# Attention turn: the running-maximum scan is widened to two positions per edge, with new layouts for its operands and results

A Trainium2 kernel in raw Bass, reviewed for correctness before it was run.

## The reference

~~~python
import numpy as np
import jax
import jax.numpy as jnp
def _softmax(x, axis=-1):
    return jax.nn.softmax(x, axis=axis)
def _gelu(x):
    return jax.nn.gelu(x, approximate=True)
def _silu(x):
    return jax.nn.silu(x)
def _sigmoid(x):
    return jax.nn.sigmoid(x)
def _layernorm(x, axis=-1, eps=1e-05):
    m = jnp.mean(x, axis=axis, keepdims=True)
    v = jnp.var(x, axis=axis, keepdims=True)
    return (x - m) / jnp.sqrt(v + eps)
def _scatter_add(tgt, idx, src, axis=0):
    return tgt.at[idx].add(src)
def _segment_sum(src, seg, n):
    return jax.ops.segment_sum(src, seg, n)
kernel_name = 'mk_gnn_preln_d2_gnn_r16_6fbc54'
def setup_inputs(seed: int=0):
    np.random.seed(seed)
    _w = jnp.asarray
    def _rec_inputs():
        import jax
        import jax.numpy as jnp
        _gk = jax.random.key(seed)
        x = -0.000202 + 1 * jax.random.normal(jax.random.fold_in(_gk, 1), (6250, 64), jnp.float32)
        src = jax.random.randint(jax.random.fold_in(_gk, 2), (200000,), 0, 6250, jnp.int32)
        dst = jax.random.randint(jax.random.fold_in(_gk, 3), (200000,), 0, 6250, jnp.int32)
        _o = jnp.argsort(dst, stable=True)
        src = src[_o]
        dst = dst[_o]
        edge_attr_16 = 0.000312547 + 1.00004 * jax.random.normal(jax.random.fold_in(_gk, 11), (200000, 16), jnp.float32)
        return (x, src, dst, edge_attr_16)
    x, src, dst, edge_attr_16 = _rec_inputs()
    def _L0_gnn_setup():
        import jax, jax.numpy as jnp
        import numpy as np
        N = 6250
        E = 62500
        C = 64
        H = 4
        O = C // H
        NEG_SLOPE = 0.2
        def _gatv2_layer(x, src, dst, Wl, Wr, a, b):
            xl = (x @ Wl).reshape(N, H, O)
            xr = (x @ Wr).reshape(N, H, O)
            s = jax.nn.leaky_relu(xl[src] + xr[dst], NEG_SLOPE)
            e = jnp.einsum('eho,ho->eh', s, a)
            m = jax.ops.segment_max(e, dst, num_segments=N)
            ex = jnp.exp(e - m[dst])
            denom = jax.ops.segment_sum(ex, dst, num_segments=N)
            alpha = ex / (denom[dst] + 1e-16)
            out = jax.ops.segment_sum(xl[src] * alpha[:, :, None], dst, num_segments=N)
            return out.reshape(N, H * O) + b
        key = jax.random.key(seed)
        ks = jax.random.split(key, 14)
        x = jax.random.normal(ks[0], (N, C), dtype=jnp.float32)
        edge_index = jax.random.randint(ks[1], (2, E), 0, N, dtype=jnp.int64)
        s = 1.0 / np.sqrt(C)
        params = {}
        for l in range(3):
            params[f'Wl{l + 1}'] = jax.random.normal(ks[2 + 4 * l], (C, H * O), dtype=jnp.float32) * s
            params[f'Wr{l + 1}'] = jax.random.normal(ks[3 + 4 * l], (C, H * O), dtype=jnp.float32) * s
            params[f'a{l + 1}'] = jax.random.normal(ks[4 + 4 * l], (H, O), dtype=jnp.float32) * s
            params[f'b{l + 1}'] = jnp.zeros((H * O,), dtype=jnp.float32)
        return {'x': x, 'edge_index': edge_index, **params}
    _L0_gnn_all = _L0_gnn_setup()
    _L0_gnn_in = {k: v for k, v in _L0_gnn_all.items() if k in ('Wl1', 'Wr1', 'a1', 'b1', 'Wl2', 'Wr2', 'a2', 'b2', 'Wl3', 'Wr3', 'a3', 'b3')}
    del _L0_gnn_all
    def _L1_gnn_setup():
        import jax, jax.numpy as jnp
        import numpy as np
        N_NODES = 3125
        N_EDGES = 62500
        IN_SIZE = 64
        OUT_SIZE = 64
        EDGE_DIM = 16
        BN_EPS = 1e-05
        GIN_EPS = 0.0
        key = jax.random.key(seed)
        ks = jax.random.split(key, 10)
        s = 1.0 / np.sqrt(IN_SIZE)
        return {'x': jax.random.normal(ks[0], (N_NODES, IN_SIZE), dtype=jnp.float32), 'edge_index': jax.random.randint(ks[1], (2, N_EDGES), 0, N_NODES, dtype=jnp.int64), 'edge_attr': jax.random.normal(ks[2], (N_EDGES, EDGE_DIM), dtype=jnp.float32), 'W_edge': jax.random.uniform(ks[3], (IN_SIZE, EDGE_DIM), jnp.float32, -s, s), 'b_edge': jnp.zeros((IN_SIZE,), jnp.float32), 'W1': jax.random.uniform(ks[4], (OUT_SIZE, IN_SIZE), jnp.float32, -s, s), 'b1': jnp.zeros((OUT_SIZE,), jnp.float32), 'gamma': jnp.ones((OUT_SIZE,), jnp.float32), 'beta': jnp.zeros((OUT_SIZE,), jnp.float32), 'W2': jax.random.uniform(ks[5], (OUT_SIZE, OUT_SIZE), jnp.float32, -1.0 / np.sqrt(OUT_SIZE), 1.0 / np.sqrt(OUT_SIZE)), 'b2': jnp.zeros((OUT_SIZE,), jnp.float32)}
    _L1_gnn_all = _L1_gnn_setup()
    _L1_gnn_in = {k: v for k, v in _L1_gnn_all.items() if k in ('W_edge', 'b_edge', 'W1', 'b1', 'gamma', 'beta', 'W2', 'b2')}
    del _L1_gnn_all
    return {'x': x, 'src': src, 'dst': dst, 'edge_attr_16': edge_attr_16, 'L0_gnn_Wl1': _L0_gnn_in['Wl1'], 'L0_gnn_Wr1': _L0_gnn_in['Wr1'], 'L0_gnn_a1': _L0_gnn_in['a1'], 'L0_gnn_b1': _L0_gnn_in['b1'], 'L0_gnn_Wl2': _L0_gnn_in['Wl2'], 'L0_gnn_Wr2': _L0_gnn_in['Wr2'], 'L0_gnn_a2': _L0_gnn_in['a2'], 'L0_gnn_b2': _L0_gnn_in['b2'], 'L0_gnn_Wl3': _L0_gnn_in['Wl3'], 'L0_gnn_Wr3': _L0_gnn_in['Wr3'], 'L0_gnn_a3': _L0_gnn_in['a3'], 'L0_gnn_b3': _L0_gnn_in['b3'], 'L1_gnn_W_edge': _L1_gnn_in['W_edge'], 'L1_gnn_b_edge': _L1_gnn_in['b_edge'], 'L1_gnn_W1': _L1_gnn_in['W1'], 'L1_gnn_b1': _L1_gnn_in['b1'], 'L1_gnn_gamma': _L1_gnn_in['gamma'], 'L1_gnn_beta': _L1_gnn_in['beta'], 'L1_gnn_W2': _L1_gnn_in['W2'], 'L1_gnn_b2': _L1_gnn_in['b2']}
def reference(x, src, dst, edge_attr_16, L0_gnn_Wl1, L0_gnn_Wr1, L0_gnn_a1, L0_gnn_b1, L0_gnn_Wl2, L0_gnn_Wr2, L0_gnn_a2, L0_gnn_b2, L0_gnn_Wl3, L0_gnn_Wr3, L0_gnn_a3, L0_gnn_b3, L1_gnn_W_edge, L1_gnn_b_edge, L1_gnn_W1, L1_gnn_b1, L1_gnn_gamma, L1_gnn_beta, L1_gnn_W2, L1_gnn_b2):
    import jax
    import jax.numpy as jnp
    def _L0_gnn_ref(x, edge_index, Wl1, Wr1, a1, b1, Wl2, Wr2, a2, b2, Wl3, Wr3, a3, b3):
        import jax, jax.numpy as jnp
        import numpy as np
        N = 6250
        E = 62500
        C = 64
        H = 4
        O = C // H
        NEG_SLOPE = 0.2
        def _gatv2_layer(x, src, dst, Wl, Wr, a, b):
            xl = (x @ Wl).reshape(N, H, O)
            xr = (x @ Wr).reshape(N, H, O)
            s = jax.nn.leaky_relu(xl[src] + xr[dst], NEG_SLOPE)
            e = jnp.einsum('eho,ho->eh', s, a)
            m = jax.ops.segment_max(e, dst, num_segments=N)
            ex = jnp.exp(e - m[dst])
            denom = jax.ops.segment_sum(ex, dst, num_segments=N)
            alpha = ex / (denom[dst] + 1e-16)
            out = jax.ops.segment_sum(xl[src] * alpha[:, :, None], dst, num_segments=N)
            return out.reshape(N, H * O) + b
        src, dst = (edge_index[0], edge_index[1])
        h = jax.nn.relu(_gatv2_layer(x, src, dst, Wl1, Wr1, a1, b1))
        h = jax.nn.relu(_gatv2_layer(h, src, dst, Wl2, Wr2, a2, b2))
        h = _gatv2_layer(h, src, dst, Wl3, Wr3, a3, b3)
        return h
    def _L1_gnn_ref(x, edge_index, edge_attr, W_edge, b_edge, W1, b1, gamma, beta, W2, b2):
        import jax, jax.numpy as jnp
        import numpy as np
        N_NODES = 3125
        N_EDGES = 62500
        IN_SIZE = 64
        OUT_SIZE = 64
        EDGE_DIM = 16
        BN_EPS = 1e-05
        GIN_EPS = 0.0
        src = edge_index[0]
        dst = edge_index[1]
        ea = edge_attr @ W_edge.T + b_edge
        msg = jax.nn.relu(x[src] + ea)
        agg = jax.ops.segment_sum(msg, dst, num_segments=x.shape[0])
        h = (1.0 + GIN_EPS) * x + agg
        h = h @ W1.T + b1
        mean = jnp.mean(h, axis=0)
        var = jnp.var(h, axis=0)
        h = gamma * (h - mean) * jax.lax.rsqrt(var + BN_EPS) + beta
        h = jax.nn.relu(h)
        return h @ W2.T + b2
    edge_index = jnp.stack([src, dst])
    h = jnp.maximum(_layernorm(x, axis=-1), 0.0)
    x = x + _L0_gnn_ref(h, edge_index, L0_gnn_Wl1, L0_gnn_Wr1, L0_gnn_a1, L0_gnn_b1, L0_gnn_Wl2, L0_gnn_Wr2, L0_gnn_a2, L0_gnn_b2, L0_gnn_Wl3, L0_gnn_Wr3, L0_gnn_a3, L0_gnn_b3)
    h = jnp.maximum(_layernorm(x, axis=-1), 0.0)
    x = x + _L1_gnn_ref(h, edge_index, edge_attr_16, L1_gnn_W_edge, L1_gnn_b_edge, L1_gnn_W1, L1_gnn_b1, L1_gnn_gamma, L1_gnn_beta, L1_gnn_W2, L1_gnn_b2)
    return x
_drawn_inputs = setup_inputs
def setup_inputs(seed=0):
    import zlib
    import numpy as np
    out = dict(_drawn_inputs(seed))
    spreads = {'L0_gnn_b1': (0.0, 0.1),
     'L0_gnn_b2': (0.0, 0.1),
     'L0_gnn_b3': (0.0, 0.1),
     'L1_gnn_b_edge': (0.0, 0.1),
     'L1_gnn_b1': (0.0, 2.0),
     'L1_gnn_gamma': (1.0, 0.2),
     'L1_gnn_beta': (0.0, 0.1),
     'L1_gnn_b2': (0.0, 0.1)}
    factors = {'L0_gnn_Wr1': 200.0,
     'L0_gnn_a1': 2.777,
     'L0_gnn_Wr2': 200.0,
     'L0_gnn_a2': 64.0,
     'L0_gnn_Wr3': 200.0,
     'L0_gnn_a3': 200.0}
    for name, (base, spread) in spreads.items():
        noise = np.random.default_rng([zlib.crc32(name.encode()), seed]).standard_normal(out[name].shape)
        drawn = base * np.exp(spread * noise) if base else spread * noise
        out[name] = jnp.asarray(drawn.astype(out[name].dtype))
    for name, factor in factors.items():
        out[name] = (out[name] * factor).astype(out[name].dtype)
    return out
~~~

## The kernel before

This version passed the check below.

Parts that the change does not touch are left out, as marked.

~~~python
from contextlib import ExitStack
import numpy as np
import concourse.bass as bass
from concourse import mybir
ALU = mybir.AluOpType
ACT = mybir.ActivationFunctionType
AX = mybir.AxisListType
F32 = mybir.dt.float32
BF16 = mybir.dt.bfloat16
F32R = mybir.dt.float32r
I16 = mybir.dt.int16
I32 = mybir.dt.int32
P = 128
N, C, H, O = 6250, 64, 4, 16
E, KE = 200000, 16
LAYERS = 3
G = 16
J = 1568
TURNS = J // G
PAIRS = TURNS // 2
FETCHED = (4, 5)
PAIR = sum(FETCHED)
STEPS = TURNS + 2
STEP_PAIRS = PAIRS + 1
MOST = max(FETCHED)
SHARES = tuple(((0, n - 2), (n - 2, n)) for n in FETCHED)
SHARE_BANK = (0, MOST - 2)
GD = tuple(G - n for n in FETCHED)
AHEAD_AT = tuple(GD[0] - PAIR + k * FETCHED[0] for k in range(2))
EP = P * J
B = 49
NB = P * B
GB = 7
GROUPS = B // GB
EC = tuple(n * P for n in FETCHED)
HOT = tuple(GB * n for n in EC)
ECX, HOTX = max(EC), max(HOT)
PARTS = 2
BUILD_FIRST = 3
ROUND = 1.5 * 2.0 ** 23
G1 = G + 1
HO = O + 1
FO = 5
SUMS = (0, FO * 4, 36, 52, 68)
LIN_SUMS = (0, 22, 43, 64)
V = H * HO
TW = C + H
WW = TW + C
ROW = V + H
SR = 196
SROWS = EP // SR
ZERO_ROW = EP
NEG = -1.0e38
EPS = 1e-5
SLOPE = 0.2
LAST_PAD = N - (P - 1) * B
HALF_GB = GB // 2
COLS_G = (HALF_GB + 1) * P
LAST_GROUPS, LAST_REST = LAST_PAD // GB, LAST_PAD % GB
assert LAST_REST == 2 * HALF_GB
def build(nc, t):
    with ExitStack() as ctx:
        def sb(name, shape, dt=F32):
            return ctx.enter_context(nc.sbuf_tensor("sb_" + name, shape, dt))
        def sem(name):
            return ctx.enter_context(nc.semaphore(name))
        def two(name):
            return [sem(f"{name}{k}") for k in range(2)]
        xl_table = nc.dram_tensor("xl_table", (NB, TW), F32, kind="Internal").ap()
        xr_table = nc.dram_tensor("xr_table", (NB, C), F32, kind="Internal").ap()
        marks = nc.dram_tensor("marks", (EP + NB, C), F32, kind="Internal").ap()
        state_rows = nc.dram_tensor("state_rows", (EP + 1, ROW), F32, kind="Internal").ap()
        agg_rows = nc.dram_tensor("agg_rows", (EP + 1, C), F32, kind="Internal").ap()
        splitters = nc.dram_tensor("splitters", (SROWS,), I32, kind="Internal").ap()
        codes = nc.dram_tensor("codes", (STEPS, HOTX), I16, kind="Internal").ap()
        hots = nc.dram_tensor("hots", (STEPS, P, HOTX), BF16, kind="Internal").ap()
# ... lines 77 to 81 left out
        XR = sb("XR", [P, B, C])
# ... lines 83 to 89 left out
        with ExitStack() as early:
            hot_f = [early.enter_context(nc.sbuf_tensor(f"sb_hot_f{k}", [P, max(HOT[k], B * ROW)], F32)) for k in range(2)]
            wide = early.enter_context(nc.sbuf_tensor("sb_wide", [P, 2 * NB + 256], F32))
# ... lines 93 to 98 left out
        XL = hot_f[1][:, 0:B * TW].rearrange("p (b r) -> p b r", b=B)
# ... lines 100 to 149 left out
        ra = sb("ra", [P, 2, P])
        local = sb("local", [P, ROW])
        lane_no = sb("lane_no", [P, P])
        fix_part = sb("fix_part", [P, P])
        fix_block = sb("fix_block", [P, B])
        fix_mask = sb("fix_mask", [P, B])
        mm = sb("mm", [P, HO, H])
        mw = sb("mw", [P, 2, V])
        carry_in = sb("carry_in", [P, 2, V])
        idx = sb("idx", [P, 2, G], I32)
        xl = sb("xl", [P, 2, G, TW])
        mark = sb("mark", [P, 2, G, C])
        same_c = sb("same_c", [P, C, G])
        split_all = mark[:, 0].rearrange("p g c -> p (g c)").bitcast(I32)
        split_hit = mark[:, 1].rearrange("p g c -> p (g c)")
        xr_carry = sb("xr_carry", [P, C])
        neg_h = sb("neg_h", [P, H, G1])
        s = sb("s", [P, G, C])
        lr = sb("lr", [P, G, C])
        e_in = sb("e_in", [P, 2, H, G1])
        m_run = sb("m_run", [P, 2, H, G1])
        wf_arg = sb("wf_arg", [P, 2, H, G])
        v_in = sb("v_in", [P, V, G1])
        v_g = sb("v_g", [P, G, C])
        s_run = sb("s_run", [P, V, G1])
        turn_out = sb("turn_out", [P, 2, G, ROW])
        pe_src = s[0:STEPS].rearrange("p g c -> p (g c)")[:, 0:ECX].bitcast(I32)
        pe_tmp = lr[0:STEPS].rearrange("p g c -> p (g c)")[:, 0:ECX]
        out_flat = turn_out[:].rearrange("p k g r -> p (k g r)")
        src_r = out_flat[:, 0:3 * STEP_PAIRS * PAIR].rearrange("p (a n) -> p a n", a=3)
        pe_codes = [xl[0:STEPS, 1].rearrange("p g c -> p (g c)")[:, 0:3 * ECX // 2].bitcast(I16),
                    v_g[0:STEPS].rearrange("p g c -> p (g c)")[:, 0:3 * ECX // 2].bitcast(I16),
                    out_flat[0:STEPS, 3 * STEP_PAIRS * PAIR:3 * STEP_PAIRS * PAIR + ECX // 2].bitcast(I16)]
# ... lines 183 to 193 left out
        pG = ctx.enter_context(nc.psum_tensor("pG", [P, MOST, 512], F32))
        pT, pP = pG[:, 0:2, :], pG[:, 2:4, :]
        pB = ctx.enter_context(nc.psum_tensor("pB", [P, 1536], F32))
# ... lines 197 to 270 left out
        s_u, s_uc, s_sq, s_bnstd, s_bnp, s_y = (sem(n) for n in (
            "u_product", "u_copied", "u_squared", "bn_std_ready", "bn_params", "y_ready"))
        s_mean, s_total, s_fold = sem("mean_ready"), sem("totals_ready"), sem("halves_folded")
        s_o, s_final, s_result = sem("o_product"), sem("final_ready"), sem("result_out")
        def chain(eng, signal, base=0):
            count = [0]
            def done(ins):
                count[0] += 1
                ins.then_inc(signal, 1)
            def last():
                eng.wait_ge(signal, base + count[0])
            return done, last, count
        K_TURN, K_ENDS, K_NODE = 5, 10, 4 * GROUPS
        LAYER_ROWS = tuple(16 * (PAIRS * GD[k] - (PAIR, 0)[k]) for k in range(2))
        def rows_of(l, before, k):
            return l * LAYER_ROWS[k] + before * (16 * GD[k]) + 16 * (AHEAD_AT[0], GD[1])[k]
        block = ctx.enter_context(nc.Block())
        @block.sync
        def _(sp):
            sp.dma_start(dst_i, t["dst_edges"]).then_inc(s_dst, 16)
            sp.dma_start(dst_before_i, t["dst_before"]).then_inc(s_dst, 16)
            sp.dma_start(run_next[:, :], t["dst_next_run"]).then_inc(s_dst, 16)
            sp.dma_start(x[:].rearrange("p b c -> p (b c)"), t["x_nodes"].rearrange("(p b) c -> p (b c)", p=P)).then_inc(s_x, 16)
            sp.dma_start(ident[:, :], t["identity"]).then_inc(s_const, 16)
            sp.dma_start(node_no[:, :], t["node_no"]).then_inc(s_const, 16)
# ... lines 296 to 305 left out
            with sp.Fori(0, J * C // (B * C)) as i:
                sp.dma_start(marks_runs[:, bass.ds(i * (B * C), B * C)], zeros[:, 0:B * C]).then_inc(s_filled, 16)
            sp.dma_start(b_all[:, :], t["b_rows"].partition_broadcast(P)).then_inc(s_late, 16)
            for half in range(2):
# ... lines 310 to 331 left out
            def load_mark(turn, k):
                sp.dma_start(mark[:, k].rearrange("p g c -> p (g c)"),
                             marks_runs[:, bass.ds(turn * (G * C), G * C)]).then_inc(s_mark[k], 16)
            def load_attr(turn, k):
                sp.dma_start(attr[:, k, :], t["attr_t"][bass.ds(turn, 1)].rearrange("a p q -> (a p) q")).then_inc(s_attr[k], 16)
            def next_idx(l, before, turn, k):
                sp.wait_ge(s_xl[k], rows_of(l, before, k))
                sp.sem_inc(s_passed, 1)
                load_idx(turn, k)
            def load_idx(turn, k):
                sp.dma_start(idx[:, k, :], t["src_edges"][:, bass.ds(turn * G, G)]).then_inc(s_idx[k], 16)
            def load_hot(step, k):
                sp.dma_start(staged[k].rearrange("p m e -> p (m e)"),
                             hots[bass.ds(step, 1)].rearrange("a p e -> (a p) e")[:, 0:HOT[k]]).then_inc(s_hot_in[k], 16)
            def store_turn(turn_all, turn, k):
                sp.wait_ge(s_out, turn_all + 1)
                sp.sem_inc(s_passed, 1)
                sp.dma_start(state_runs[:, bass.ds(turn * (G * ROW), G * ROW)],
                             turn_out[:, k].rearrange("p g r -> p (g r)")).then_inc(s_stored[k], 16)
            def last_rows_copied(l):
                sp.wait_ge(s_last_out, l + 1)
# ... lines 353 to 364 left out
            def store_hot(step, k):
                sp.dma_start(hots[bass.ds(step, 1)].rearrange("a p e -> (a p) e")[:, 0:HOT[k]], staged[k].rearrange("p m e -> p (m e)")).then_inc(s_hot_out[k], 16)
            def load_code(stored, widened, step, k):
                sp.wait_ge(s_hot_out[k], stored * 16)
# ... lines 369 to 465 left out
        def _(pool):
# ... lines 467 to 477 left out
            pool.wait_ge(s_index, 1)
            def turn_gathers(use, k, blocks):
                pool.wait_ge(s_used[k], use)
                pool.wait_ge(s_idx[k], (use + 1) * 16)
# ... lines 482 to 524 left out
        def _(pe):
# ... lines 526 to 553 left out
            def attention_layer(l, first):
# ... lines 555 to 579 left out
                with pe.Fori(0, STEP_PAIRS) as i:
                    for k in range(2):
                        for q in range(2):
                            pe.wait_ge(s_wide[q], l * STEPS + 2 * i + (k + 1))
                            pe.sem_inc(s_passed, 1)
                            pe_gather(l * STEPS + 2 * i + k, q, k)
                pe.wait_ge(s_fin, l + 1)
                pe.sem_inc(s_passed, 1)
                pe.transpose(pT[0:V, 0, 0:P], fin_s[:, :], ident[:, :])
                pe.transpose(pT[0:V, 0, P:2 * P], fin_m[:].rearrange("p o h -> p (o h)"), ident[:, :]).then_inc(s_finT, 1)
                pe.wait_ge(s_rsc, l + 1)
                pe.sem_inc(s_passed, 1)
# ... lines 592 to 602 left out
            with pe.Fori(0, PAIRS) as i:
                for k in range(2):
# ... lines 605 to 618 left out
                    pe_gather(2 * i + (LAYERS * STEPS + k), 1, k, C)
            pe.wait_ge(s_fin, LAYERS + 1)
            pe.transpose(pT[0:C, 0, 0:P], fin_s[:, 0:C], ident[:, :]).then_inc(s_finT, 1)
            pe.wait_ge(s_rsc, LAYERS + 1)
# ... lines 623 to 655 left out
        def _(act):
            def copy(out, in_):
                return act.activation(out, in_, ACT.Copy)
            act.wait_ge(s_zero, 1)
# ... lines 660 to 668 left out
            def rows_copied(selected, used, q, k, n=TW, ahead=False):
                act.wait_ge(s_sel[q], selected)
                act.wait_ge(s_used[k], used)
                lo, hi, bank = share(k, q)
                buf, at = (0, AHEAD_AT[k]) if ahead else (k, GD[k])
                copy(xl[:, buf, at + lo:at + hi, 0:n], pG[:, bank:bank + hi - lo, 0:n]).then_inc(s_rows[q], 1)
            def turn_masks(i, k):
                copy(pick_turn[:, k, :, 0:FETCHED[k]], pick[:, :, bass.ds(i * PAIR + k * FETCHED[0], FETCHED[k])]).then_inc(s_mask, 1)
            def spread_same(scanned, turn):
                act.wait_ge(s_xr, scanned)
                copy(same_c[:, :, 1:G], same[:, bass.ds(turn, 1), 2:G1].to_broadcast([P, C, G - 1])).then_inc(s_same, 1)
            def spread_neg(turn):
                act.activation(neg_h[:, :, :], same[:, bass.ds(turn, 1), :].to_broadcast([P, H, G1]), ACT.Identity, bias=neg_col[:, 0:1], scale=-NEG).then_inc(s_e_carried, 1)
            def turn_marks(marked, k):
                act.wait_ge(s_mark[k], marked)
                copy(xr[:, :, 1:G].rearrange("p c g -> p g c"), mark[:, k, 1:G, :]).then_inc(s_xrin, 1)
            def widen(ready, filled, used, k, q, n=TW):
                act.wait_ge(ready[k], filled)
                act.sem_inc(s_passed, 1)
                act.wait_ge(s_pg[q], used)
                act.sem_inc(s_passed, 1)
                lo, hi, bank = share(k, q)
                copy(hot[k][:, :, lo * P:hi * P], staged[k][:, :, lo * P:hi * P]).then_inc(s_wide[q], 1)
            def widen_both(ready, filled, used, k, n=TW):
                for q in range(2):
# ... lines 694 to 696 left out
                if fresh:
                    widen(s_hot, i + (k + 3), used, 1 - k, 0)
                else:
                    widen(s_hot_in, (l * STEP_PAIRS + i) * 16 - (STEP_PAIRS - 3 - k) * 16, used, 1 - k, 0)
            def widen_second(l, i, k, fresh):
                used = l * STEPS + 2 * i + (k + 3)
                if fresh:
                    widen(s_hot, i + 3, used, k, 1)
                else:
                    widen(s_hot_in, (l * STEP_PAIRS + i) * 16 - (STEP_PAIRS - 3) * 16, used, k, 1)
            def hand_out_max(stored, k):
                act.wait_ge(s_stored[k], stored)
                copy(turn_out[:, k, :, V:ROW], m_run[:, k, :, 1:G1].rearrange("p h g -> p g h"))
            def hand_out_part(parts_done, k, lo, hi):
                act.wait_ge(s_first_sums, parts_done)
                return copy(turn_out[:, k, :, lo:hi], s_run[:, lo:hi, 1:G1].rearrange("p v g -> p g v"))
            def hand_out(all_done, k):
                act.wait_ge(s_sums, all_done)
                copy(turn_out[:, k, :, 0:V], s_run[:, :, 1:G1].rearrange("p v g -> p g v")).then_inc(s_out, 1)
            def hand_out_linear(all_done, stored, turn, k):
                act.wait_ge(s_sums, all_done)
                act.wait_ge(s_stored[k], stored)
                rows = turn_out[:, k].rearrange("p g r -> p (g r)")[:, 0:G * C]
                copy(rows.rearrange("p (g c) -> p g c", g=G), lin_run[:, :, 1:G1].rearrange("p c g -> p g c")).then_inc(s_out, 1)
                act.wait_ge(s_out, all_done)
                act.dma_start(agg_runs[:, bass.ds(turn * (G * C), G * C)], rows).then_inc(s_stored[k], 16)
            def sums_factors():
                act.activation(v_denom, wf_arg[:, 0], ACT.Exp)
                return act.activation(f_part[:, :, :, 1:G1], wf_arg[:, 1].unsqueeze(1).to_broadcast([P, FO, H, G]), ACT.Exp)
            def sums_carry():
                copy(v_in[:, :, 0:1], s_run[:, :, G:G1])
            def attention_turn(l, i, k, fresh=False, ahead=3):
                use = l * PAIRS + i
# ... lines 730 to 733 left out
                if not last:
                    act.wait_ge(s_added, turn_all + 1)
                    copy(xr_carry[:, :].unsqueeze(2), xr[:, :, G - 1:G]).then_inc(s_xr_carried, 1)
                act.wait_ge(s_args, turn_all + 1)
                act.activation(w_last if last else w_turn, wf_arg[:, 0], ACT.Exp).then_inc(s_w, 1)
                if last:
                    sums_factors().then_inc(s_f, 1)
                    act.wait_ge(s_f, turn_all + 1)
                    act.sem_inc(s_v, 1)
                    hand_out_max(use * 16, k)
                    for part in range(3):
                        ins = hand_out_part(l * 3 + (part + 1), k, SUMS[part], SUMS[part + 1])
                    ins.then_inc(s_out, 1)
                else:
                    act.wait_ge(s_xr_carried, l * (TURNS - 1) + turn + 1)
                    act.sem_inc(s_passed, 1)
                    turn_marks((use + k + 1) * 16, 1 - k)
                    act.wait_ge(s_used[k], use + 1)
                    sums_factors().then_inc(s_f, 1)
                    rows_copied(selected, use + k, 0, 1 - k)
                    copy(v_turn[:, 0:C, :].rearrange("p c g -> p g c"), v_g[:].rearrange("p g (h o) -> p g o h", h=H)).then_inc(s_v, 1)
                    copy(e_in[:, 0, :, 0:1], m_run[:, k, :, G:G1])
                    spread_neg(turn + 1)
                    if ahead >= 2:
                        widen_second(l, i, k, fresh)
                        spread_same(turn_all + 2, turn + 2)
                        turn_masks(i + 2, k)
                    rows_copied(selected, use + k, 1, 1 - k)
                if not last:
                    act.wait_ge(s_sums, turn_all + 1)
                    sums_carry()
                    hand_out_max(use * 16, k)
                    hand_out(turn_all + 1, k)
                if ahead >= 3:
                    widen_first(l, i, k, fresh)
            def attention_layer(l, fresh):
                for g in range(GROUPS):
                    act.wait_ge(s_hT, l * GROUPS + (g + 1))
                    copy(hT[:, 0:4, :], pT[0:C, 0, :].rearrange("p (i q) -> p i q", i=4))
                    copy(hT[:, 4:GB, :], pT[0:C, 1, 0:3 * P].rearrange("p (i q) -> p i q", i=3)).then_inc(s_hTc, 1)
                    act.wait_ge(s_pp, l * GROUPS + (g + 1))
                    for lo, both in ((0, pG[:, 2, 0:3 * WW]), (3, pG[:, 3, 0:3 * WW]), (6, pB[:, 0:WW])):
# ... lines 776 to 827 left out
            def low_part(g):
                act.wait_ge(s_left, g + 1)
                copy(xl_part[1][:, g * GB * TW:(g + 1) * GB * TW], left).then_inc(s_parts, 1)
            for g in range(GROUPS):
                sl = slice(g * GB, (g + 1) * GB)
# ... lines 833 to 841 left out
                act.wait_ge(s_gin, g + 1)
                copy(xl_part[0][:, g * GB * TW:(g + 1) * GB * TW], XL[:, sl, :].rearrange("p b c -> p (b c)")).then_inc(s_high, 1)
            low_part(GROUPS - 1)
            def linear_carry(turn):
                copy(same_part.rearrange("p (c g) -> p c g", g=G1), same[:, bass.ds(turn, 1), :].to_broadcast([P, LIN_SUMS[1], G1]))
                copy(v_lin[:, :, 0:1], lin_run[:, :, G:G1]).then_inc(s_same, 1)
            def relu_rows(turn, turn_all):
                act.wait_ge(s_sums, turn_all)
# ... lines 850 to 895 left out
            def squares(g):
                act.wait_ge(s_mean, 2)
                act.wait_ge(s_uc, g + 1)
                sl = slice(g * COLS_G, (g + 1) * COLS_G)
                act.activation(zT[:, sl], uT[:, sl], ACT.Square, bias=bn[:, 2:3]).then_inc(s_sq, 1)
            for g in range(GROUPS):
                act.wait_ge(s_zT, g + 1)
                copy(z4[:, g, 0:HALF_GB, :].rearrange("c j q -> c (j q)"), pT[:, 0, 0:HALF_GB * P])
                copy(z4[0:C, g, HALF_GB, :], pT[0:C, 0, HALF_GB * P:COLS_G]).then_inc(s_zTc, 1)
                if g:
                    squares(g - 1)
                act.wait_ge(s_u, g + 1)
                act.activation(uT[:, g * COLS_G:(g + 1) * COLS_G], pP[:, 0, :], ACT.Identity, bias=cols[:, 0:1]).then_inc(s_uc, 1)
            squares(GROUPS - 1)
            act.wait_ge(s_bnstd, 1)
            act.activation(bn[:, 5:6], bn[:, 4:5], ACT.Sqrt).then_inc(s_bnstd, 1)
            act.wait_ge(s_bnp, 1)
            for g in range(GROUPS):
                sl = slice(g * COLS_G, (g + 1) * COLS_G)
                act.activation(zT[:, sl], uT[:, sl], ACT.Relu, bias=bn[:, 8:9], scale=bn[:, 7:8]).then_inc(s_y, 1)
        @block.vector
        def _(dve):
            tt, ts, cp, red = dve.tensor_tensor, dve.tensor_scalar, dve.tensor_copy, dve.tensor_reduce
            def over(ap, n):
                return ap.unsqueeze(len(ap.shape)).to_broadcast(list(ap.shape) + [n])
            def blocks(ap, n):
                return ap.unsqueeze(1).to_broadcast([P, n] + list(ap.shape[1:]))
            done, last, steps = chain(dve, s_pro)
            def layernorm(dst, src, std_before, done, last):
                done(red(stat[:, 0, :], src, AX.X, ALU.add)); last()
                done(ts(stat[:, 0, :], stat[:, 0, :], 1.0 / C, None, ALU.mult)); last()
                centred = XL[:, :, 0:C]
                done(tt(centred, src, over(stat[:, 0, :], C), ALU.subtract)); last()
                done(tt(dst, centred, centred, ALU.mult)); last()
                done(red(stat[:, 1, :], dst, AX.X, ALU.add)); last()
                ts(stat[:, 1, :], stat[:, 1, :], 1.0 / C, EPS, ALU.mult, ALU.add).then_inc(s_std, 1)
                dve.wait_ge(s_std, std_before + 2)
                done(dve.reciprocal(stat[:, 3, :], stat[:, 2, :])); last()
                return dve.scalar_tensor_tensor(out=dst, in0=centred, scalar=0.0, in1=over(stat[:, 3, :], C),
                                                op0=ALU.max, op1=ALU.mult)
            dve.memset(node_rows, 0.0).then_inc(s_zero, 1)
            dve.memset(w1_pair[:], 0.0)
            dve.memset(w2_pair[:], 0.0)
            dve.memset(w_blk[:], 0.0).then_inc(s_wblk0, 1)
            dve.memset(group_sum[:], 0.0)
            dve.memset(group_sq[:], 0.0)
            dve.memset(f_flat, 0.0)
            dve.memset(same_c[:, :, 0:1], 0.0)
            dve.memset(same[:, :, 0:1], 0.0)
            dve.memset(neg_col[:, :], NEG)
            dve.memset(rs[:], 0.0)
            dve.memset(rm[:], NEG)
            dve.memset(floor_all[:, 0:LAYERS - 1], 0.0)
            dve.memset(floor_all[:, LAYERS - 1:LAYERS], -3.0e38)
            dve.memset(next_lane[:], 0.0)
            dve.wait_ge(s_dst, 48)
            cp(split_s[:, :], dst_i.rearrange("p (k r) -> p k r", r=SR)[:, :, SR - 1]).then_inc(s_split, 1)
            grid = "p (n g) -> p n g"
            done(tt(same[:, :, 1:G1], dst_i.rearrange(grid, g=G), dst_before_i.rearrange(grid, g=G), ALU.is_equal)); last()
            cp(run_first[:, :], dst_i[:, 0:1])
            cp(run_f[:, 0:1], dst_i[:, 0:1])
            cp(run_f[:, 1:2], dst_before_i[:, 0:1])
            cp(run_f[:, 2:3], dst_i[:, J - 1:J])
            done(cp(run_f[:, 3:4], run_next[:, 0:1])); last()
            cp(cont_in[:, 0, :], run_f[:, 1:2].to_broadcast([P, P]))
            cp(cont_in[:, 1, :], run_f[:, 2:3].to_broadcast([P, P])).then_inc(s_contT, 1)
            done(tt(split_hit[:, 0:SROWS], dst_i[:, 0:SROWS], run_f[:, 0:1].to_broadcast([P, SROWS]), ALU.is_equal)); last()
            done(red(run_f[:, 4:5], split_hit[:, 0:SROWS], AX.X, ALU.add)); last()
            rest = J - SROWS
            done(tt(split_hit[:, 0:rest], dst_i[:, SROWS:J], run_f[:, 0:1].to_broadcast([P, rest]), ALU.is_equal)); last()
            done(red(run_f[:, 5:6], split_hit[:, 0:rest], AX.X, ALU.add)); last()
            dve.wait_ge(s_const, 80)
# ... lines 968 to 979 left out
            done(tt(cont[:, :], cont[:, :], pT[:, 0, P:2 * P], ALU.is_equal)); last()
            ts(cont_neg[:, :], cont[:, :], -NEG, NEG, ALU.mult, ALU.add).then_inc(s_contT, 1)
            dve.wait_ge(s_src, 32)
            for n_i, tmp, out in ((pe_src, pe_tmp, None), (pe_src_r, src_r_flat, src_r_flat)):
# ... lines 984 to 1010 left out
            for g in range(GROUPS):
# ... lines 1012 to 1015 left out
                done(ts(part, part, float(SROWS - 1), None, ALU.min)); last()
                cp(search_row[:, g * GB:(g + 1) * GB], part).then_inc(s_srow, 1)
                if g >= 2:
                    count_searched(g - 2)
# ... lines 1020 to 1073 left out
            def cut_parts(g, base):
# ... lines 1075 to 1078 left out
                done(tt(left, src, xl_part[0][:, sl].bitcast(F32), ALU.subtract)); last()
                cp(xl_part[1][:, sl], left).then_inc(s_parts, 1)
            def begin_xr(turn_all, turn, k, carried):
                dve.wait_ge(s_xrin, turn_all + 1)
# ... lines 1083 to 1086 left out
            def scan_xr(turn_all):
                dve.wait_ge(s_xr_begun, turn_all + 1)
                dve.wait_ge(s_same, turn_all + 1)
                xr_flat = xr.rearrange(flat3)
                dve.tensor_tensor_scan(xr_flat, same_c[:].rearrange(flat3), xr_flat, 0.0, ALU.mult, ALU.add).then_inc(s_xr, 1)
            def scan_sums(factors, lo, hi):
                return dve.tensor_tensor_scan(s_run[:, lo:hi, :].rearrange(flat3), factors[:, 0:(hi - lo) * G1],
# ... lines 1094 to 1099 left out
            def attention_turn(l, i, k, last=False, build=False):
                use = l * PAIRS + i
                turn = 2 * i + k
                turn_all = l * TURNS + 2 * i + k
                step_all = l * STEPS + 2 * i + (k + 2)
                done, steps_done, steps = chain(dve, s_turn, turn_all * K_TURN)
                dve.wait_ge(s_xr, turn_all + 1)
                for q in range(2):
                    dve.wait_ge(s_rows[q], step_all + 1)
                dve.wait_ge(s_xl[k], rows_of(l, i, k))
                tt(s[:], xl[:, k, :, 0:C], xr.rearrange("p c g -> p g c"), ALU.add).then_inc(s_added, 1)
                dve.wait_ge(s_added, turn_all + 1)
                done(dve.scalar_tensor_tensor(out=lr[:], in0=s[:], scalar=0.0, in1=blocks(a_turn, G), op0=ALU.max, op1=ALU.mult)); steps_done()
                e_turn = e_in[:, 0, :, 1:G1]
                done(red(e_turn.rearrange("p h g -> p g h"), lr[:].rearrange("p g (h o) -> p g h o", h=H), AX.X, ALU.add)); steps_done()
                done(tt(e_turn, e_turn, xl[:, k, :, C:TW].rearrange("p g h -> p h g"), ALU.add)); steps_done()
                dve.wait_ge(s_e_carried, turn_all + 1)
                done(dve.tensor_tensor_scan(m_run[:, k].rearrange(flat3), neg_h[:].rearrange(flat3), e_in[:, 0].rearrange(flat3),
                                            0.0, ALU.add, ALU.max)); steps_done()
                done(tt(e_in[:, 1, :, 1:G1], m_run[:, k, :, 0:G], neg_h[:, :, 1:G1], ALU.add)); steps_done()
                tt(wf_arg[:], e_in[:, :, :, 1:G1], blocks(m_run[:, k, :, 1:G1], 2), ALU.subtract).then_inc(s_args, 1)
                xl_heads = xl[:, k, :, 0:C].rearrange("p g (h o) -> p g h o", h=H)
                weights = over((w_last if last else w_turn).rearrange("p h g -> p g h"), O)
                if last:
                    dve.wait_ge(s_w, turn_all + 1)
                    dve.wait_ge(s_v, turn_all)
                    tt(v_heads, xl_heads, weights, ALU.mult).then_inc(s_used[k], 1)
                    dve.wait_ge(s_used[k], use + 1)
                    dve.wait_ge(s_f, turn_all + 1)
                    dve.wait_ge(s_v, turn_all + 1)
                    dve.wait_ge(s_out, turn_all)
                    for part in range(3):
                        scan_sums(f_flat, SUMS[part], SUMS[part + 1]).then_inc(s_first_sums, 1)
                    scan_sums(f_flat, SUMS[3], SUMS[4]).then_inc(s_sums, 1)
                else:
# ... lines 1135 to 1166 left out
                    scan_sums(f_flat, SUMS[1], SUMS[2])
                    dve.wait_ge(s_pick, picks + 4)
                    dve.sem_inc(s_passed, 1)
                    select_stage(1 - k, 1, 2).then_inc(s_sel[1], 1)
                    scan_sums(f_flat, SUMS[2], SUMS[3])
                    scan_sums(f_flat, SUMS[3], SUMS[4]).then_inc(s_sums, 1)
                assert steps[0] == K_TURN, steps[0]
            def attention_layer(l, build, nodes=True):
                for g in range(GROUPS):
                    dve.wait_ge(s_xlxr, l * GROUPS + (g + 1))
                    cut_parts(g, l * (2 * GROUPS))
                ts(a_turn, a_all[:, bass.ds(l * C, C)], 1.0 - SLOPE, None, ALU.mult)
                dve.memset(e_in[:, 0, :, 0:1], NEG)
                dve.memset(v_in[:, :, 0:1], 0.0)
                for step in range(3):
                    for q in range(2):
                        select_rows(l * STEPS + (step + 1), l * STEPS + (step + 1), l * (2 * STEPS) + (2 * step + q), step % 2, q)
                    if build:
                        codes_here(1 + step // 2, step % 2)
                        build_one_hot(step % 2, 0, GB).then_inc(s_hot[step % 2], 1)
                dve.wait_ge(s_xr_first, (l + 1) * 16)
                cp(xr_carry[:, :], xr_first[:, :]).then_inc(s_start, 1)
                dve.wait_ge(s_start, l + 1)
                dve.sem_inc(s_passed, 1)
                begin_xr(l * TURNS, slice(0, 1), 0, None)
# ... lines 1192 to 1201 left out
                dve.wait_ge(s_stored[1], (l * PAIRS + (PAIRS - 1)) * 16)
                cp(turn_out[:, 1, :, SUMS[3]:V], s_run[:, SUMS[3]:V, 1:G1].rearrange("p v g -> p g v")).then_inc(s_last_out, 1)
                run_ends(l)
                if nodes:
                    node_groups(l)
            def spread(lo, hi, n=V):
                sl = slice(lo * GB, hi * GB)
                tt(spread_mend[:, sl, 0:n], mend_p[:, 0:n].unsqueeze(1).to_broadcast([P, (hi - lo) * GB, n]),
                   over(fix_block[:, sl], n), ALU.mult).then_inc(s_mend, 1)
            def fix_group(l, g, n=V):
                sl = slice(g * GB, (g + 1) * GB)
                dve.wait_ge(s_nrow[g], (l + 1) * (16 * GB))
                dve.sem_inc(s_passed, 1)
                dve.wait_ge(s_fix, l * GROUPS + (g + 1))
                dve.sem_inc(s_passed, 1)
                dve.copy_predicated(node_rows[:, sl, 0:n], over(fix_mask[:, sl].bitcast(I32), n), pF[:, :, 0:n]).then_inc(s_fixed, 1)
                dve.wait_ge(s_fixed, l * GROUPS + (g + 1))
            def run_ends(l):
                done, last, steps = chain(dve, s_ends, l * K_ENDS)
                done(cp(fin_s[:, :], s_run[:, :, G]))
                cp(fin_m[:], blocks(m_run[:, 1, :, G], HO)).then_inc(s_fin, 1)
                last()
                dve.wait_ge(s_finT, l + 1)
                done(dve.tensor_tensor_scan(rm[0:V, 1:P + 1], cont_neg[0:V, :], pT[0:V, 0, P:2 * P], NEG, ALU.add, ALU.max)); last()
                done(tt(ra[0:V, 0, :], rm[0:V, 0:P], rm[0:V, 1:P + 1], ALU.subtract)); last()
                done(tt(ra[0:V, 0, :], ra[0:V, 0, :], cont_neg[0:V, :], ALU.add)); last()
                tt(ra[0:V, 1, :], pT[0:V, 0, P:2 * P], rm[0:V, 1:P + 1], ALU.subtract).then_inc(s_rarg, 1)
                dve.wait_ge(s_rexp, l + 1)
                done(tt(rt[0:V, :], rt[0:V, :], pT[0:V, 0, 0:P], ALU.mult)); last()
                dve.tensor_tensor_scan(rs[0:V, 1:P + 1], rf[0:V, :], rt[0:V, :], 0.0, ALU.mult, ALU.add).then_inc(s_rsc, 1)
                dve.wait_ge(s_rback, l + 1)
                done(cp(carry_in[:], pP[:, 0, 0:2 * P].rearrange("p (a v) -> p a v", a=2)[:, :, 0:V])); last()
                dve.wait_ge(s_local, (l + 1) * 16)
                carried_m = carry_in[:, 1, :].rearrange("p (o h) -> p o h", h=H)
                local_m = blocks(local[:, V:ROW], HO)
                done(tt(mm[:], carried_m, local_m, ALU.max)); last()
                mw_h = mw[:].rearrange("p a (o h) -> p a o h", h=H)
                tt(mw_h[:, 0], local_m, mm[:], ALU.subtract)
                tt(mw_h[:, 1], carried_m, mm[:], ALU.subtract).then_inc(s_marg, 1)
                dve.wait_ge(s_mexp, l + 1)
                done(tt(mw[:, 0, :], mw[:, 0, :], local[:, 0:V], ALU.mult))
# ... lines 1243 to 1247 left out
            def node_groups(l):
                cp(row_p, b_all[:, bass.ds(l * C, C)])
                done, last, steps = chain(dve, s_node, l * K_NODE)
                for g in range(GROUPS):
# ... lines 1252 to 1258 left out
                    done(tt(h[:, sl, :], h[:, sl, :], blocks(row_p, GB), ALU.add)); last()
                    ts(h[:, sl, :], h[:, sl, :], floor_all[:, bass.ds(l, 1)], None, ALU.max).then_inc(s_h, 1)
                assert steps[0] == K_NODE, steps[0]
            dve.wait_ge(s_late, 144)
# ... lines 1263 to 1273 left out
            def left_part(g):
                dve.wait_ge(s_high, g + 1)
                dve.wait_ge(s_parts, LAYERS * GROUPS + g)
                src = XL[:, g * GB:(g + 1) * GB, :].rearrange("p b c -> p (b c)")
                tt(left, src, xl_part[0][:, g * GB * TW:(g + 1) * GB * TW].bitcast(F32), ALU.subtract).then_inc(s_left, 1)
            def input_group(g):
                sl = slice(g * GB, (g + 1) * GB)
# ... lines 1281 to 1291 left out
                centred = XL[:, sl, 0:C]
                tt(centred, x[:, sl, :], over(mean_p, C), ALU.subtract).then_inc(s_centred, 1)
                dve.memset(XL[:, sl, C:TW], 0.0)
                if g:
# ... lines 1296 to 1302 left out
                done(dve.scalar_tensor_tensor(out=h[:, sl, :], in0=centred, scalar=0.0, in1=over(rstd_p, C),
                                              op0=ALU.max, op1=ALU.mult)); last()
                tt(centred, h[:, sl, :], blocks(row_p, GB), ALU.add).then_inc(s_gin, 1)
            for g in range(GROUPS):
                input_group(g)
# ... lines 1308 to 1341 left out
            cp(turn_out[:, 1].rearrange("p g r -> p (g r)")[:, 0:G * C].rearrange("p (g c) -> p g c", g=G)[:, :, LIN_SUMS[2]:C],
               lin_run[:, LIN_SUMS[2]:C, 1:G1].rearrange("p c g -> p g c")).then_inc(s_last_out, 1)
            cp(fin_s[:, 0:C], lin_run[:, :, G]).then_inc(s_fin, 1)
            dve.wait_ge(s_finT, LAYERS + 1)
            dve.tensor_tensor_scan(rs[0:C, 1:P + 1], cont[0:C, :], pT[0:C, 0, 0:P], 0.0, ALU.mult, ALU.add).then_inc(s_rsc, 1)
# ... lines 1347 to 1398 left out
def kernel(**inputs):
# ... lines 1400 to 1444 left out
    t = {k: nc.dram_tensor(k, v.shape, mybir.dt.from_np(v.dtype), kind="ExternalInput").ap() for k, v in data.items()}
    t["out"] = nc.dram_tensor("out", (NB, C), F32, kind="ExternalOutput").ap()
# ... lines 1447 to 1450 left out
~~~

## The change

Each edge gets two places in the running-maximum scan. The first holds the maximum passed on from the edge before, and the second holds the maximum reached with the edge's own score. The scan then leaves the passed-on value in memory, so the separate add that rebuilt it and the wait behind it go away, and `K_TURN` falls from 5 to 4. The scores and both scan results share one tensor, `maxima`, so a single strided operand feeds both exponent arguments to one subtract.

~~~diff
--- before.py
+++ after.py
@@ -38,8 +38,11 @@
 PARTS = 2
 BUILD_FIRST = 3
 ROUND = 1.5 * 2.0 ** 23
 G1 = G + 1
+GX = 2 * G + 1
+HX = H * GX
+LOWEST = -3.0e38
 HO = O + 1
 FO = 5
 SUMS = (0, FO * 4, 36, 52, 68)
 LIN_SUMS = (0, 22, 43, 64)
@@ -162,13 +165,22 @@
         same_c = sb("same_c", [P, C, G])
         split_all = mark[:, 0].rearrange("p g c -> p (g c)").bitcast(I32)
         split_hit = mark[:, 1].rearrange("p g c -> p (g c)")
         xr_carry = sb("xr_carry", [P, C])
-        neg_h = sb("neg_h", [P, H, G1])
+        neg_h = sb("neg_h", [P, H, GX])
         s = sb("s", [P, G, C])
         lr = sb("lr", [P, G, C])
-        e_in = sb("e_in", [P, 2, H, G1])
-        m_run = sb("m_run", [P, 2, H, G1])
+        maxima = sb("maxima", [P, 2 + 4 * HX])
+        e_in = maxima[:, 0:HX].rearrange("p (h x) -> p h x", h=H)
+        m_run = [maxima[:, at:at + HX].rearrange("p (h x) -> p h x", h=H) for at in (HX + 1, 2 * HX + 1)]
+        m_last = [m_run[k][:, :, GX - 1:GX] for k in range(2)]
+        def reached(ap):
+            return ap[:, :, 1:GX].rearrange("p h (g t) -> p h g t", t=2)[:, :, :, 1]
+        def passed(ap):
+            return ap[:, :, 1:GX].rearrange("p h (g t) -> p h g t", t=2)[:, :, :, 0]
+        def terms_and_passed(k):
+            both = maxima[:, 2:2 + 2 * (k + 1) * HX].rearrange("p (a r) -> p a r", a=2)[:, :, 0:HX]
+            return both.rearrange("p a (h x) -> p a h x", h=H)[:, :, :, 0:2 * G].rearrange("p a h (g t) -> p a h g t", t=2)[:, :, :, :, 0]
         wf_arg = sb("wf_arg", [P, 2, H, G])
         v_in = sb("v_in", [P, V, G1])
         v_g = sb("v_g", [P, G, C])
         s_run = sb("s_run", [P, V, G1])
@@ -279,9 +291,9 @@
                 ins.then_inc(signal, 1)
             def last():
                 eng.wait_ge(signal, base + count[0])
             return done, last, count
-        K_TURN, K_ENDS, K_NODE = 5, 10, 4 * GROUPS
+        K_TURN, K_ENDS, K_NODE = 4, 10, 4 * GROUPS
         LAYER_ROWS = tuple(16 * (PAIRS * GD[k] - (PAIR, 0)[k]) for k in range(2))
         def rows_of(l, before, k):
             return l * LAYER_ROWS[k] + before * (16 * GD[k]) + 16 * (AHEAD_AT[0], GD[1])[k]
         block = ctx.enter_context(nc.Block())
@@ -677,9 +689,9 @@
             def spread_same(scanned, turn):
                 act.wait_ge(s_xr, scanned)
                 copy(same_c[:, :, 1:G], same[:, bass.ds(turn, 1), 2:G1].to_broadcast([P, C, G - 1])).then_inc(s_same, 1)
             def spread_neg(turn):
-                act.activation(neg_h[:, :, :], same[:, bass.ds(turn, 1), :].to_broadcast([P, H, G1]), ACT.Identity, bias=neg_col[:, 0:1], scale=-NEG).then_inc(s_e_carried, 1)
+                act.activation(passed(neg_h), same[:, bass.ds(turn, 1), 1:G1].to_broadcast([P, H, G]), ACT.Identity, bias=neg_col[:, 0:1], scale=-NEG).then_inc(s_e_carried, 1)
             def turn_marks(marked, k):
                 act.wait_ge(s_mark[k], marked)
                 copy(xr[:, :, 1:G].rearrange("p c g -> p g c"), mark[:, k, 1:G, :]).then_inc(s_xrin, 1)
             def widen(ready, filled, used, k, q, n=TW):
@@ -705,9 +717,9 @@
                 else:
                     widen(s_hot_in, (l * STEP_PAIRS + i) * 16 - (STEP_PAIRS - 3) * 16, used, k, 1)
             def hand_out_max(stored, k):
                 act.wait_ge(s_stored[k], stored)
-                copy(turn_out[:, k, :, V:ROW], m_run[:, k, :, 1:G1].rearrange("p h g -> p g h"))
+                copy(turn_out[:, k, :, V:ROW], reached(m_run[k]).rearrange("p h g -> p g h"))
             def hand_out_part(parts_done, k, lo, hi):
                 act.wait_ge(s_first_sums, parts_done)
                 return copy(turn_out[:, k, :, lo:hi], s_run[:, lo:hi, 1:G1].rearrange("p v g -> p g v"))
             def hand_out(all_done, k):
@@ -751,9 +763,9 @@
                     act.wait_ge(s_used[k], use + 1)
                     sums_factors().then_inc(s_f, 1)
                     rows_copied(selected, use + k, 0, 1 - k)
                     copy(v_turn[:, 0:C, :].rearrange("p c g -> p g c"), v_g[:].rearrange("p g (h o) -> p g o h", h=H)).then_inc(s_v, 1)
-                    copy(e_in[:, 0, :, 0:1], m_run[:, k, :, G:G1])
+                    copy(e_in[:, :, 0:1], m_last[k])
                     spread_neg(turn + 1)
                     if ahead >= 2:
                         widen_second(l, i, k, fresh)
                         spread_same(turn_all + 2, turn + 2)
@@ -942,8 +954,11 @@
             dve.memset(f_flat, 0.0)
             dve.memset(same_c[:, :, 0:1], 0.0)
             dve.memset(same[:, :, 0:1], 0.0)
             dve.memset(neg_col[:, :], NEG)
+            dve.memset(neg_h[:], 0.0)
+            dve.memset(neg_h[:, :, 0:1], NEG)
+            dve.memset(passed(e_in), LOWEST)
             dve.memset(rs[:], 0.0)
             dve.memset(rm[:], NEG)
             dve.memset(floor_all[:, 0:LAYERS - 1], 0.0)
             dve.memset(floor_all[:, LAYERS - 1:LAYERS], -3.0e38)
@@ -1109,16 +1124,15 @@
                 dve.wait_ge(s_xl[k], rows_of(l, i, k))
                 tt(s[:], xl[:, k, :, 0:C], xr.rearrange("p c g -> p g c"), ALU.add).then_inc(s_added, 1)
                 dve.wait_ge(s_added, turn_all + 1)
                 done(dve.scalar_tensor_tensor(out=lr[:], in0=s[:], scalar=0.0, in1=blocks(a_turn, G), op0=ALU.max, op1=ALU.mult)); steps_done()
-                e_turn = e_in[:, 0, :, 1:G1]
+                e_turn = reached(e_in)
                 done(red(e_turn.rearrange("p h g -> p g h"), lr[:].rearrange("p g (h o) -> p g h o", h=H), AX.X, ALU.add)); steps_done()
                 done(tt(e_turn, e_turn, xl[:, k, :, C:TW].rearrange("p g h -> p h g"), ALU.add)); steps_done()
                 dve.wait_ge(s_e_carried, turn_all + 1)
-                done(dve.tensor_tensor_scan(m_run[:, k].rearrange(flat3), neg_h[:].rearrange(flat3), e_in[:, 0].rearrange(flat3),
+                done(dve.tensor_tensor_scan(m_run[k].rearrange(flat3), neg_h[:].rearrange(flat3), e_in.rearrange(flat3),
                                             0.0, ALU.add, ALU.max)); steps_done()
-                done(tt(e_in[:, 1, :, 1:G1], m_run[:, k, :, 0:G], neg_h[:, :, 1:G1], ALU.add)); steps_done()
-                tt(wf_arg[:], e_in[:, :, :, 1:G1], blocks(m_run[:, k, :, 1:G1], 2), ALU.subtract).then_inc(s_args, 1)
+                tt(wf_arg[:], terms_and_passed(k), blocks(reached(m_run[k]), 2), ALU.subtract).then_inc(s_args, 1)
                 xl_heads = xl[:, k, :, 0:C].rearrange("p g (h o) -> p g h o", h=H)
                 weights = over((w_last if last else w_turn).rearrange("p h g -> p g h"), O)
                 if last:
                     dve.wait_ge(s_w, turn_all + 1)
@@ -1175,9 +1189,9 @@
                 for g in range(GROUPS):
                     dve.wait_ge(s_xlxr, l * GROUPS + (g + 1))
                     cut_parts(g, l * (2 * GROUPS))
                 ts(a_turn, a_all[:, bass.ds(l * C, C)], 1.0 - SLOPE, None, ALU.mult)
-                dve.memset(e_in[:, 0, :, 0:1], NEG)
+                dve.memset(e_in[:, :, 0:1], NEG)
                 dve.memset(v_in[:, :, 0:1], 0.0)
                 for step in range(3):
                     for q in range(2):
                         select_rows(l * STEPS + (step + 1), l * STEPS + (step + 1), l * (2 * STEPS) + (2 * step + q), step % 2, q)
@@ -1218,9 +1232,9 @@
                 dve.wait_ge(s_fixed, l * GROUPS + (g + 1))
             def run_ends(l):
                 done, last, steps = chain(dve, s_ends, l * K_ENDS)
                 done(cp(fin_s[:, :], s_run[:, :, G]))
-                cp(fin_m[:], blocks(m_run[:, 1, :, G], HO)).then_inc(s_fin, 1)
+                cp(fin_m[:], blocks(m_last[1].rearrange("p h x -> p (h x)"), HO)).then_inc(s_fin, 1)
                 last()
                 dve.wait_ge(s_finT, l + 1)
                 done(dve.tensor_tensor_scan(rm[0:V, 1:P + 1], cont_neg[0:V, :], pT[0:V, 0, P:2 * P], NEG, ALU.add, ALU.max)); last()
                 done(tt(ra[0:V, 0, :], rm[0:V, 0:P], rm[0:V, 1:P + 1], ALU.subtract)); last()
~~~

## The check

The check is the build for the chip, then a run in the instruction-level simulator with its race detector on. The run must end, and the outputs must be finite and agree with the reference within bounds. The ways it can end:

A. it passes
B. a data race: two accesses to the same memory (SBUF, PSUM or DRAM) that nothing orders, a PSUM bank conflict among them
C. a semaphore race: a wait that different increments can meet, or an increment or clear that is not ordered with a wait and can change what the wait sees
D. deadlock or hang: instructions wait on each other for ever, whether the build finds the cycle, the simulator stops, or the run times out
E. NaN or inf turns up in an output or on the way
F. wrong values: finite, but they differ from the reference by more than the check allows
G. a read of memory that was never written or still holds another tile's data, or an access out of bounds
H. the build refuses the kernel: no space, an operand or instruction that the hardware rules do not allow, or a check of the builder such as low-precision accumulation
I. the chip stops the program with an error

## The review, before the run

**Indices.** `GX` = 33 and `HX` = 132. `e_in` takes columns 0–131 of `maxima`, `m_run[0]` 133–264 and `m_run[1]` 265–396.
- `terms_and_passed(0)` starts at 2 with block step 132. Its elements are 2+33h+2g, which is `reached(e_in)`, and 134+33h+2g, which is `passed(m_run[0])`.
- For k=1 the block step is 264, and the second block is 266+33h+2g, which is `passed(m_run[1])`.
- The slice ends at 530, exactly the tensor's width. Gap column 132 is never read. Three free dims were already used here.

**Recurrence.** Place 0 adds NEG and takes the carry. A passed place adds 0 or NEG against -3e38. A reached place adds 0 against the score.
- The lowest sum is about -2e38, so it stays finite and above `LOWEST`.
- `passed - reached` equals the old `e_in[:, 1] - m_run`. `m_last` is place 32, the reached place of g=15. Values are unchanged.

**Initialisation.**
- `e_in`: place 0 is set per layer, passed places once, reached places by the reduce.
- `neg_h`: place 0 and the reached zeros are set once, passed places by `spread_neg`.
- The scan writes all 132 places of `m_run[k]`. No visible code uses `neg_h` or `e_in` as scratch.

**Counts.** The turn's `done` calls are now the `lr` product, the reduce, the add and the scan. That is four, as the `K_TURN` assert requires.

**Vector against Scalar.**
- `spread_neg(turn + 1)` and the carry copy come after `act.wait_ge(s_args, turn_all + 1)`, so the scan has finished with `neg_h` and `e_in`.
- The next scan waits on `s_e_carried`.
- `m_run[k]` alternates as before, and `hand_out_max` reads only its own half.
- The first `spread_neg` needs `same`, which the Vector engine writes after these memsets, so it is ordered behind them.

**Build.** SBUF grows by 1032 bytes per partition for `maxima` and 256 for `neg_h`. The heavy aliasing suggests little room, but the total is not visible. `m_last[1].rearrange("p h x -> p (h x)")` merges a step of 33 with a size-one dim. That should fold, but it rests on how `rearrange` treats size one.

**Least trusted place.** The prologue now has two neighbouring Vector instructions on overlapping bytes:

`dve.memset(neg_h[:], 0.0)`
`dve.memset(neg_h[:, :, 0:1], NEG)`

Both write place 0 of every head: 4 words on each partition, columns 0, 33, 66 and 99. Neither carries an increment, and no wait stands between them. If the zero landed last, the head boundary would add 0 and one head's maximum would leak into the next.

Queue order alone is weak evidence of safety. The Trainium skill's VectorE page says the drain between Vector operations is no data-visibility fence, although what it measured is read-after-write.

The rest of the kernel never relies on queue order for overlapping accesses on the Vector or Scalar engine. The Scalar engine waits on its own `s_xr_carried` before `turn_marks` overwrites the `xr` column it has just read. That wait guards a same-engine write-after-read in the hot loop, which suggests that the detector treats same-engine accesses as unordered without a completion wait. The two `floor_all` memsets use disjoint slices. `same_c[:, :, 0:1]` and `same[:, :, 0:1]` do not overlap another memset either.

The new `passed(e_in)` memset is disjoint from place 0. The `neg_h` pair is the only visible unguarded overlap. Zeroing `reached(neg_h)` instead of the whole tensor would remove it. The remaining doubt is whether the detector accepts write-after-write within one in-order engine.

Chances: A 38%, B 46%, C 1%, D 1%, E 1%, F 2%, G 2%, H 8%, I 1%.

Forecast: B

## The result

The version failed with a data race.

~~~text
RaceCondition: Single-core race (core 0)
WRITE(sb_neg_h) without proper synchronization with prior op WRITE(sb_neg_h) which is DVE instruction #11, but this WRITE is only synchronized with DVE instructions through #0.
Prior Instruction I-4023 : DVE Memset out=[dt.float32@sb_neg_h_set:[[132, 128], [1, 132]]] mode=Const constant=0 
Current Instruction I-4024 : DVE Memset out=[dt.float32@sb_neg_h_set:[[132, 128], [33, 4]]] mode=Const constant=4271273625 
~~~

## The repair

A later version passed the same check. Against the failing version:

~~~diff
--- before.py
+++ after.py
@@ -949,19 +949,19 @@
             dve.memset(w1_pair[:], 0.0)
             dve.memset(w2_pair[:], 0.0)
             dve.memset(w_blk[:], 0.0).then_inc(s_wblk0, 1)
             dve.memset(group_sum[:], 0.0)
             dve.memset(group_sq[:], 0.0)
             dve.memset(f_flat, 0.0)
             dve.memset(same_c[:, :, 0:1], 0.0)
             dve.memset(same[:, :, 0:1], 0.0)
             dve.memset(neg_col[:, :], NEG)
-            dve.memset(neg_h[:], 0.0)
+            dve.memset(reached(neg_h), 0.0)
             dve.memset(neg_h[:, :, 0:1], NEG)
             dve.memset(passed(e_in), LOWEST)
             dve.memset(rs[:], 0.0)
             dve.memset(rm[:], NEG)
             dve.memset(floor_all[:, 0:LAYERS - 1], 0.0)
             dve.memset(floor_all[:, LAYERS - 1:LAYERS], -3.0e38)
             dve.memset(next_lane[:], 0.0)
             dve.wait_ge(s_dst, 48)
             cp(split_s[:, :], dst_i.rearrange("p (k r) -> p k r", r=SR)[:, :, SR - 1]).then_inc(s_split, 1)
~~~

## Why

**The fault.** Two neighbouring lines in the Vector prologue write the same bytes, and nothing orders them:

`dve.memset(neg_h[:], 0.0)`
`dve.memset(neg_h[:, :, 0:1], NEG)`

The first covers all of `neg_h`. With `H` = 4 and `GX` = 33 that is 132 words per partition, which the message prints as `[1, 132]`. The second covers place 0 of each head: columns 0, 33, 66 and 99, printed as `[33, 4]`. Its constant, 4271273625, is 0xFE967699, the fp32 bit pattern of -1.0e38, which is `NEG`. The two writes share those four words on every partition.

**The order of events.** Counting from `dve.memset(node_rows, 0.0)` as the first Vector instruction, the whole-tensor memset of `neg_h` is the eleventh. That matches "DVE instruction #11". Neither memset of `neg_h` carries an increment, and the Vector engine has executed no wait by then. Its first is `dve.wait_ge(s_dst, 48)`, several lines further down.

So nothing tells the second memset that any earlier Vector instruction has completed, and the message says it is synchronized only "through #0". The detector does not accept position in the Vector engine's queue as an order between two overlapping writes. It wants a wait that shows the first has completed.

**Why the change brought it in.** Before the change no memset in the printed lines touched `neg_h`. `spread_neg` wrote all `G1` places of each head in one activation. Place 0 came out as `NEG` because `same[:, :, 0:1]` is zero and the bias is `neg_col`. After the change `spread_neg` writes only `passed(neg_h)`. The constant places therefore need a setup of their own, and it was written as fill everything, then patch a part.

**The repair.** One line changes: `dve.memset(reached(neg_h), 0.0)`. Within a head, `reached` names places 2, 4, … 32, `passed` names 1, 3, … 31, and place 0 stands alone. That is 16 + 16 + 1 = 33, so every place has one writer:
- the zero memset writes the reached places;
- the `NEG` memset writes place 0;
- `spread_neg` writes the passed places.

The two memsets of `neg_h` no longer overlap, so no order between them is needed. This cures the fault and does not merely silence the check. Dropping the zero fill of the passed places loses nothing, since each turn's scan waits on `s_e_carried`, which `spread_neg` raises. The repaired version passed the check.

The repair has no other line. It leaves the widened scan, the `maxima` layout, `terms_and_passed` and `K_TURN` = 4 as they were, so none of them was at fault. An increment on the first memset with a wait before the second should also order the pair (not run).

**What is not settled.** The report names the race and shows no output, so the run does not show whether the failing version's values would have been right.

## On a chip

The evidence does not settle it: the Trainium skill's VectorE page says the drain after a Vector operation does not make a same-engine read-after-write safe, but it reports no measurement of two overlapping writes. If the zero did land last, then by the code the scan's first step in each head would add 0 in place of `NEG`, so head 0 would start from at least the scan's initial 0.0 and each later head from at least the running maximum at the last place of the head before.

## The review in hindsight

The forecast was right, and so was the cause. The deciding step was "Neither carries an increment, and no wait stands between them", together with the count of shared words, "columns 0, 33, 66 and 99". The fix it proposed, zeroing `reached(neg_h)`, is the line that later passed.

Two flaws remain. "The rest of the kernel never relies on queue order for overlapping accesses" claims more than the visible lines can show, since many are left out. The nearer evidence was in the Vector prologue itself, where dependent steps on one buffer are separated by `done(...)` and `last()`.

The harm was also described incompletely. The review says one head's maximum would leak into the next, but head 0 has no head before it: it would take the scan's initial value 0.0 as a floor.

## What to carry to other kernels

When a tensor that one instruction used to fill becomes partly constant, list the writers of each element and see that the setup instructions do not overlap. A whole-tensor fill followed by a patch of a part is two overlapping writes, and the race detector refused such a pair here, on the Vector engine with no completion wait between them. Splitting the fill into disjoint slices takes this overlap away. Check then that every element still has a writer, and that each write is known to be complete, by a wait or an explicit drain, before the first read of that element.
